# A change to a kernel

A Trainium2 kernel in raw Bass. Each change is traced through the code before it is run; then its result is given, and at the end why.

## The inputs

From the reference program:

~~~python
kernel_name = 'mk_seq_postln_d2_jaxref_r4_0a384d'
~~~

The reference program's inputs, by name, type and shape:

~~~text
L0_attn_x: float32 [4, 2048, 256]
L0_attn_qkv_w: float32 [768, 256]
L0_attn_out_w: float32 [256, 256]
L0_attn_hex_w: float32 [6, 256]
L0_attn_hamming_lambda_logit: float32 []
L0_attn_q6_w: float32 [6, 256]
L0_attn_transforms: float32 [7, 6, 6]
L0_attn_transform_weights: float32 [16, 7]
L0_attn_scale_logit: float32 []
L0_attn_sips_alpha: float32 [1]
L0_attn_sips_beta: float32 [1]
L0_ffn_kernel: float32 [256, 256]
L0_ffn_bias: float32 [256]
L0_ffn_a: float32 [256, 16]
L0_ffn_b: float32 [16, 256]
L1_attn_Wq: float32 [256, 256]
L1_attn_Wk: float32 [256, 256]
L1_attn_Wv: float32 [256, 256]
L1_attn_Wo: float32 [256, 256]
L1_ffn_W_r: float32 [256, 256]
L1_ffn_W_k: float32 [256, 256]
L1_ffn_W_v: float32 [256, 256]
L1_ffn_mu_r: float32 [256]
L1_ffn_mu_k: float32 [256]
~~~

## The kernel

This version passes the check below. Parts that the changes do not touch are left out, as marked.

~~~python
from contextlib import ExitStack
import concourse.bass as bass
from concourse import mybir
F32 = mybir.dt.float32
BF16 = mybir.dt.bfloat16
I32 = mybir.dt.int32
ACT = mybir.ActivationFunctionType
ALU = mybir.AluOpType
AX = mybir.AxisListType
B, T, D = 4, 2048, 256
H, HD = 16, 16
P = 128
DC = D // P
TG = 512
GB = T // TG
TT = TG // P
# ... lines 17 to 19 left out
NHQ = H // HQ
NF = 12
VW = 32
NS = 6
NPART = 3
QROWS = NS * HD
FROWS = NS * NF
MASKED = -1.0e30
# ... lines 28 to 31 left out
def wait(eng, sem, value, passed, apart=False):
    eng.wait_ge(sem, value)
    if apart or eng.engine in APART:
        eng.sem_inc(passed, 1)
class Count:
    CREDIT = 8
    def __init__(self, sem, passed, unit=1):
        self.sem, self.passed, self.unit = sem, passed, unit
    def start(self, eng):
        eng.sem_inc(self.sem, self.CREDIT * self.unit)
    def done(self, ins):
        ins.then_inc(self.sem, self.unit)
    def wait(self, eng, item, apart=False):
        wait(eng, self.sem, (item + (1 + self.CREDIT)) * self.unit, self.passed, apart)
class Stores:
    def __init__(self, sems, passed, n=1):
        self.sems, self.passed, self.unit = sems, passed, 16 * n
    def start(self, eng):
        for sem in self.sems:
            eng.sem_inc(sem, self.unit)
    def done(self, ins, slot):
        ins.then_inc(self.sems[slot], 16)
    def wait(self, eng, slot, use):
        wait(eng, self.sems[slot], (use + 2) * self.unit, self.passed)
# ... lines 56 to 64 left out
class Phase:
# ... lines 66 to 71 left out
    def sem(self, name):
        self.sems.append(self.nc.alloc_semaphore(f"{self.name}_{name}"))
# ... lines 74 to 77 left out
    def count(self, name, unit=1):
        return Count(self.sem(name), self.passed, unit)
    def stores(self, name, slots, n=1):
        return Stores([self.sem(f"{name}{i}") for i in range(slots)], self.passed, n)
def setup_phase(nc, kn, ins):
    with ExitStack() as ctx:
        ph = Phase(nc, ctx, "setup")
        loaded, done, exps, pe_done, pool_done = (ph.sem(n) for n in ("loaded", "done", "exps", "pe_done", "pool_done"))
        tw = ph.sb("tw", [NF, H, 7])
        tr = ph.sb("tr", [NF, 6, 7])
        mx = ph.sb("mx", [NF, H])
        sm = ph.sb("sm", [NF, H])
        prod = ph.sb("prod", [NF, H, 6, 7])
        mh = ph.sb("mh", [NF, H, 6])
        mag = ph.sb("mag", [NF, H, NF])
        rowabs = ph.sb("rowabs", [NF, H])
# ... lines 94 to 103 left out
        def _(sp):
# ... lines 105 to 113 left out
            for part in range(3):
                for half in range(B * H // 32):
# ... lines 116 to 130 left out
        def _(pe):
            pe.wait_ge(exps, 4)
            pe.matmul(kn["ps"][:, 0, 0:H], kn["ones"][0:NF, :], rowabs[:], start=True, stop=True).then_inc(pe_done, 1)
        @block.vector
        def _(dve):
# ... lines 136 to 138 left out
            ch.link(dve, dve.tensor_reduce(mx[:], tw[:], AX.X, ALU.max))
            dve.tensor_tensor(tw[:], tw[:], mx[:].unsqueeze(2).to_broadcast([NF, H, 7]), ALU.subtract).then_inc(exps, 1)
# ... lines 141 to 151 left out
            ch.link(dve, dve.tensor_reduce(sm[:], tw[:], AX.X, ALU.add))
            ch.link(dve, dve.reciprocal(sm[:], sm[:]))
            ch.link(dve, dve.tensor_tensor(tw[:], tw[:], sm[:].unsqueeze(2).to_broadcast([NF, H, 7]), ALU.mult))
            for h in range(H):
                ch.link(dve, dve.tensor_tensor(prod[:, h], tr[:], tw[:, h:h + 1, :].to_broadcast([NF, 6, 7]), ALU.mult))
            ch.link(dve, dve.tensor_reduce(mh[:], prod[:], AX.X, ALU.add))
            for h in range(H):
                ch.link(dve, dve.tensor_scalar(kn["C"][:, h, 0:6], kn["ident"][0:NF, 0:6], sc[0:NF, 6:7], None, ALU.mult))
            ch.link(dve, dve.tensor_scalar(kn["C"][:, :, 6:12], mh[:], sc[0:NF, 7:8], None, ALU.mult))
# ... lines 161 to 163 left out
            dve.tensor_reduce(rowabs[:], mag[:], AX.X, ALU.add).then_inc(exps, 1)
            dve.wait_ge(pe_done, 1)
            ch.link(dve, dve.tensor_reduce(bnd[:, 0:1], kn["ps"][:, 0, 0:H], AX.X, ALU.max))
# ... lines 167 to 184 left out
def project_phase(nc, kn, layer, w, x_d, NB=B):
    rope = layer == 1
    tiles = ([] if rope else [("g", 0)]) + [("q", 0), ("q", 1), ("k", 0), ("k", 1)] + ([] if rope else [("f", 0), ("f", 1)])
    NTL = len(tiles)
    NTB = GB * NTL
    N, NG = NB * NTB, NB * GB
    R = 4
    RP = 8 if rope else NTL
    rows_of = {"q": P, "k": P, "f": 96, "g": NF}
    V_AT = (NTL // 2 - 1, NTL - 1)
# ... lines 195 to 197 left out
    with ExitStack() as ctx:
# ... lines 199 to 211 left out
        wq_s, wk_s, wv_s = (ph.sb(n, [P, DC, D]) for n in ("wq", "wk", "wv"))
# ... lines 213 to 216 left out
        vs = ph.sb("vs", [P, 2, TT, H, VW])
# ... lines 218 to 224 left out
        else:
            w12_s, f12 = ph.sb("w12", [P, DC, NF]), ph.sb("f12", [NF, 2, TG])
        n_w = 16 * (5 if rope else 4)
        ps = kn["ps"]
        block = ctx.enter_context(nc.Block())
        def tile_of(J):
            G, j = divmod(J, NTL)
            kind, m = tiles[j]
# ... lines 233 to 244 left out
        def _(sp):
            for gq in range(GB):
                load_x(sp, 0, gq)
                if gq == 0:
                    for name, t in [("wq", wq_s), ("wk", wk_s), ("wv", wv_s)]:
# ... lines 250 to 253 left out
                    else:
                        sp.dma_start(w12_s[:], w["w12"]).then_inc(w_in, 16)
            v_out.start(sp)
            for J in range(N):
                G, b, gq, j, kind, m, n, r, rp = tile_of(J)
                low.wait(sp, J)
                if rope:
                    for q in range(NHQ):
                        row = G * D + q * (HQ * HD) + m * VW
                        sp.dma_start(kn[f"{kind}_d"][:, row:row + VW, :].rearrange("k r t -> r k t"),
                                     parts[q * VW:(q + 1) * VW, rp]).then_inc(parts_out[rp], 16)
                else:
                    per = {"g": NF, "f": H * NF}.get(kind, D)
# ... lines 267 to 269 left out
                if j == NTL - 1:
                    v_sb.wait(sp, G * 2 + 1)
                    for q in range(NHQ):
                        v_out.done(sp.dma_start(
                            kn["v_d"][b * NHQ + q, :, gq * TT:(gq + 1) * TT, :],
                            vs[:, gq % 2, :, q * HQ:(q + 1) * HQ, :].rearrange("p t h n -> p t (h n)")), gq % 2)
# ... lines 276 to 281 left out
            for J in range(N - RP, N):
# ... lines 283 to 286 left out
        def _(pool):
            for c in (low, rot):
                c.start(pool)
            for s in range(N + L_LOW):
                if rope and s < N:
# ... lines 292 to 302 left out
        def _(act):
            for c in (xt_sb, hi, v_sb, feat, sq):
                c.start(act)
            def v_half(G, half):
# ... lines 307 to 309 left out
                v_sb.done(act.activation(vs[:, G % 2, 2 * half:2 * half + 2, :, 0:HD],
                                         ps[:, VB].rearrange("p (t h d) -> p t h d", t=2, h=H), ACT.Copy))
# ... lines 312 to 316 left out
            def others(G, j):
                if j in V_AT:
                    v_half(G, V_AT.index(j))
# ... lines 320 to 324 left out
            for s in range(N + L_HI):
                if rope and 1 <= s <= N:
                    others(*divmod(s - 1, NTL))
                if s >= L_HI:
# ... lines 329 to 336 left out
                    elif kind == "g":
                        prj.wait(act, J)
                        feat.done(act.activation(f12[:, G % 2], ps[0:NF, PRJ0 + r], ACT.Tanh))
# ... lines 340 to 347 left out
        def _(pe):
# ... lines 349 to 351 left out
            def transposes(G):
                b, gq = divmod(G, GB)
# ... lines 354 to 361 left out
            for s in range(N + L_NORM):
                if s < N:
# ... lines 364 to 368 left out
                    elif j == 0:
# ... lines 370 to 377 left out
                    else:
                        for c in range(DC):
                            lhs = w12_s[:, c, :] if kind == "g" else (wq_s if kind == "q" else wk_s)[:, c, m * P:(m + 1) * P]
                            mm = pe.matmul(ps[0:n, PRJ0 + r], lhs, xt[:, u, c], start=c == 0, stop=c == DC - 1)
                    prj.done(mm)
                    if j in V_AT:
                        half = V_AT.index(j)
                        v_sb.wait(pe, G * 2 + half - 1)
                        for t in range(2 * half, 2 * half + 2):
                            for c in range(DC):
                                mm = pe.matmul(ps[:, VB, (t % 2) * D:(t % 2 + 1) * D], xt[:, u, c, t * P:(t + 1) * P], wv_s[:, c, :], start=c == 0, stop=c == DC - 1)
# ... lines 389 to 399 left out
        def _(dve):
            for c in (rest, mid, mul, nmax):
                c.start(dve)
            dve.memset(vs[:], 1.0).then_inc(ones_set, 1)
            if rope:
                dve.wait_ge(w_in, n_w)
            for s in range(N + max(L_MID, L_NORM + 1)):
                if rope and s < N and s % 2 == 1:
                    G, b, gq, *_ = tile_of(s)
                    cols = slice(gq * TG, (gq + 1) * TG)
                    prj.wait(dve, s)
                    for J in (s - 1, s):
# ... lines 412 to 415 left out
                        dve.tensor_tensor(qcos[:, r], ps[:, PRJ0 + r], cos_s[:, cols], ALU.mult)
                        mul.done(dve.tensor_tensor(qsin[:, r], ps[:, PRJ0 + other], sin_s[:, cols], ALU.mult))
                if L_REST <= s < N + L_REST:
# ... lines 419 to 424 left out
                if L_MID <= s < N + L_MID:
# ... lines 426 to 429 left out
                if rope and s > L_NORM and s % 2 == 0:
# ... lines 431 to 433 left out
                    nmax.done(dve.tensor_reduce(nrm[:, 0 if kind == "q" else 1, G:G + 1], ps[:, NORM], AX.X, ALU.max))
            if rope:
                nmax.wait(dve, N // 2 - 1)
                dve.tensor_reduce(top[:, 0:2], nrm[:], AX.X, ALU.max).then_inc(fold, 1)
# ... lines 438 to 443 left out
def load_stacks(eng, kn, layer, b, quad, c, st, sem, by_head=False):
    n = 0
    def load(stack, name, per, first, shared=False):
        nonlocal n
        wide = HQ * per
        at = b * (GB * per) + c * per if shared else b * (GB * NHQ * wide) + c * (NHQ * wide) + quad * wide
        for part in range(NPART):
# ... lines 451 to 453 left out
            src = src[:, bass.ds(at, per if shared else wide), :]
            for h in range(HQ if by_head and not shared else 1):
                if shared:
                    rows, dst = src.rearrange("s r t -> r s t"), into
                elif by_head:
# ... lines 459 to 461 left out
                if first:
                    rows = rows.to_broadcast([per, n_s, rows.shape[-1]])
                eng.dma_start(dst, rows).then_inc(sem, 16)
                n += 1
    load(st["k"], "k_d", HD, False)
    load(st["q"], "q_d", HD, True)
    if layer == 0:
        load(st["g"], "g_d", NF, False, shared=True)
        load(st["f"], "f_d", NF, True)
    return n
def even_steps():
    steps = []
    for g in range(GB):
        d = g * CB
        for kb in range(d):
            steps.append(([(g, kb, 0, 0, TG)], []))
            if kb == 0 and g % 2 == 1:
                steps.append(([(g - 1, d - 2, 2 * P, 0, 2 * P), (g, d + 2, 2 * P, 2 * P, 2 * P)], [0, 2 * P]))
        steps.append(([(g, d, 0, 0, TG)], [0]))
        steps.append(([(g, d + 3, 3 * P, 0, P), (g, d + 1, P, P, 3 * P)], [0, P]))
    return steps
def attend_phase(nc, kn, layer, w=None):
    steps = even_steps()
    NST = len(steps)
    ends = [[g for g in range(GB) if max(i for i, (ps_, _) in enumerate(steps) if any(p[0] == g for p in ps_)) == s] for s in range(NST)]
    kept_at = [sum(1 for _, m in steps[:s] if m) for s in range(NST)]
    N_SET = B * NHQ
    N = N_SET * NST
    NG = N_SET * GB
    ND = sum(1 for _, m in steps if m)
    R = 4
# ... lines 493 to 522 stand in the diff
        ones_in = ph.sem("ones_in")
        stacks_in = [ph.sem(f"stacks_in{u}") for u in range(QU)]
        qk = ph.count("qk")
        th = ph.count("th")
        ex = ph.count("ex")
        sc = ph.count("sc")
        pr = ph.count("pr")
        kept = ph.count("kept")
        pv = ph.count("pv")
        o_tr, o_rc, o_mul, o_n = (ph.count(n) for n in ("o_tr", "o_rc", "o_mul", "o_n"))
        padded = ph.sem("padded")
        o_out = ph.stores("o_out", 2, HQ)
        q_s = ph.sb("q", [SR, QU, HQ, TG], BF16)
        k_s = ph.sb("k", [SR, KU, HQ, TG], BF16)
        v_s = ph.sb("v", [P, KU, CB, HQ * VW])
        if layer == 0:
            f_s = ph.sb("f", [FR, QU, HQ, TG], BF16)
            g_s = ph.sb("g", [FR, KU, TG], BF16)
            tanh_s = ph.sb("tanh", [P, 2, HQ, TG])
        prob = ph.sb("prob", [P, R, HQ, TG])
        NTB = TG // VW
        ot_s, oq_s = (ph.sb(n, [P, 2, NTB, VW]) for n in ("ot", "oq"))
        rc_s = ph.sb("rc", [P, 2, NTB])
        on_s = ph.sb("on", [P, 2, TG])
        if layer == 0:
            w_in, x_in, ones_set = ph.sem("w_in"), [ph.sem(f"x_in{u}") for u in range(2)], ph.sem("ones_set")
            bg_ps, bg_ev = ph.count("bg_ps"), ph.count("bg_ev")
            hi, rest, mid, low = (ph.count(n) for n in ("hi", "rest", "mid", "low"))
            parts_out, v_out = ph.stores("parts_out", 2), ph.stores("v_out", 2, NHQ)
            wq_s, wk_s, wv_s = (ph.sb(n, [P, DC, D]) for n in ("wq", "wk", "wv"))
            w12_s = ph.sb("w12", [P, DC, NF])
            xt_s = ph.sb("xt", [P, 2, DC, TG])
            f12 = ph.sb("f12", [NF, 2, TG])
            raw = ph.sb("raw", [P, 2, TG])
            rem = ph.sb("rem", [P, TG])
            parts = ph.sb("parts", [P, 2, 3, TG], BF16)
            vs = ph.sb("vs", [P, 2, 2, H, VW])
        ps = kn["ps"]
        N_LOAD = NPART * (4 if layer == 0 else 2) + 2
        block = ctx.enter_context(nc.Block())
        def at(S):
            it, s = divmod(S, NST)
            return (it, s) + steps[s]
        def blocks(t, masked):
            first, step = masked[0], masked[1] - masked[0] if len(masked) > 1 else P
            return t[..., first:first + step * len(masked)].rearrange("... (m n) -> ... m n", n=step)[..., 0:P]
        @block.sync
        def _(sp):
            def load(n):
                it, c = divmod(n, GB)
                qu, ku, sem = n % QU, n % KU, stacks_in[n % QU]
                st = {"q": q_s[:, qu], "k": k_s[:, ku]}
                if layer == 0:
                    st.update(f=f_s[:, qu], g=g_s[:, ku])
                done = load_stacks(sp, kn, layer, it // NHQ, it % NHQ, c, st, sem)
                shift = st["f"][FROWS:FROWS + 3] if layer == 0 else st["q"][QROWS:QROWS + 3]
                sp.dma_start(shift, kn["shift_d"][:, it * HQ:(it + 1) * HQ, c * TG:(c + 1) * TG]).then_inc(sem, 16)
                sp.dma_start(v_s[:, ku], kn["v_d"][it, :, c * CB:(c + 1) * CB, :]).then_inc(sem, 16)
                assert done + 2 == N_LOAD
            def load_x(X):
# ... lines 583 to 590 stand in the diff
                        at_kb = gq * CB + 2 * m
                        v_out.done(sp.dma_start(kn["v_d"][b * NHQ + q, :, at_kb:at_kb + 2, :],
                                                vs[:, m, :, q * HQ:(q + 1) * HQ, :].rearrange("p t h n -> p t (h n)")), m)
                    if m == 1 and X + 2 < NX:
                        load_x(X + 2)
                else:
                    low.wait(sp, tile)
                    per = {"g": NF, "f": H * NF}.get(kind, D)
                    row = b * (GB * per) + gq * per + m * n
                    parts_out.done(sp.dma_start(kn[f"{kind}_d"][:, row:row + n, :].rearrange("k r t -> r k t"), parts[0:n, tile % 2]), tile % 2)
            def projected(X):
                for tile in (X * NTL + NTL - 2, X * NTL + NTL - 1):
                    parts_out.wait(sp, tile % 2, tile // 2)
                for m in range(2):
                    v_out.wait(sp, m, X)
            def store_o(n):
                it, g = divmod(n, GB)
                o_n.wait(sp, n)
                for h in range(HQ):
                    row = it * HQ * HD + h * HD
                    o_out.done(sp.dma_start(kn["o_d"][row:row + HD, g * TG:(g + 1) * TG], on_s[VW * h:VW * h + HD, n % 2]), n % 2)
            o_out.start(sp)
            if layer == 0:
                parts_out.start(sp)
                v_out.start(sp)
                sp.dma_start(g_s[FROWS:FROWS + 3], kn["ones_d"][:, 0:KU * TG].rearrange("p (u t) -> p u t", u=KU)).then_inc(ones_in, 16)
            else:
                sp.dma_start(k_s[QROWS:QROWS + 3], kn["ones_d"][:, 0:KU * HQ * TG].rearrange("p (u h t) -> p u h t", u=KU, h=HQ)).then_inc(ones_in, 16)
            for n in range(QU):
                load(n)
                if layer == 0 and n == 0:
                    for name, t in (("wq", wq_s), ("wk", wk_s), ("wv", wv_s), ("w12", w12_s)):
# ... lines 623 to 629 stand in the diff
                        n = it * GB + g
                        if n + QU < NG:
                            o_tr.wait(sp, n)
                            b = (n + QU) // (GB * NHQ)
                            if layer == 0 and b > 0 and (n + QU) // GB % NHQ == 0:
                                projected((b - 1) * GB + (n + QU) % GB)
# ... lines 636 to 643 stand in the diff
                o_out.wait(sp, u, NG // 2 - 1)
        @block.tensor
        def _(pe):
# ... lines 647 to 680 stand in the diff
                    n = it * GB + pieces[0][0]
                    pe.wait_ge(stacks_in[n % QU], (n // QU + 1) * (16 * N_LOAD))
                if layer == 1:
                    pr.wait(pe, 2 * S + pair - 3)
                elif pair == 0:
                    th.wait(pe, S - 1)
                for h in (2 * pair, 2 * pair + 1):
                    bank = QK0 + (h if layer == 0 else 2 * ((2 * S + pair) % 3) + h % 2)
                    for g, kb, q0, col, w in pieces:
                        n, c = it * GB + g, it * GB + kb // CB
                        keys = k_s[:, c % KU, h, (kb % CB) * P:(kb % CB + 1) * P]
                        mm = pe.matmul(ps[:, bank, col:col + w], keys, q_s[:, n % QU, h, q0:q0 + w], start=True, stop=True)
                if layer == 1 or pair == 1:
                    qk.done(mm)
            def extra(S, h):
                it, _, pieces, masked = at(S)
                sc.wait(pe, S * HQ + h - 2)
                for g, kb, q0, col, w in pieces:
                    n, c = it * GB + g, it * GB + kb // CB
                    mm = pe.matmul(ps[:, E0 + h % 2, col:col + w], g_s[:, c % KU, (kb % CB) * P:(kb % CB + 1) * P], f_s[:, n % QU, h, q0:q0 + w], start=True, stop=not masked)
                    if masked:
                        mm = pe.matmul(ps[:, E0 + h % 2, col:col + P], kn["identb"][:], kn["mask_kq"][:], start=False, stop=True)
                ex.done(mm)
            def weigh(S):
                it, s, pieces, masked = at(S)
                if layer == 0:
                    pr.wait(pe, S)
                elif masked:
                    kept.wait(pe, (it * ND + kept_at[s]) * 2 + 1)
                else:
                    pr.wait(pe, S * 2 + 1)
                for g, kb, q0, col, w in pieces:
                    n, c = it * GB + g, it * GB + kb // CB
                    if kb == 0:
                        o_tr.wait(pe, n - 2)
                        X = it - 1 if g == 0 else it
                        if g in ahead and 0 <= X < NX:
                            bg_ev.wait(pe, X * NU + ahead[g])
                    for h in range(HQ):
                        mm = pe.matmul(ps[VW * h:VW * (h + 1), O0 + n % 2, q0:q0 + w], v_s[:, c % KU, kb % CB, h * VW:(h + 1) * VW], prob[:, S % R, h, col:col + w], start=kb == 0, stop=g in ends[s] and (g, kb) == [p[:2] for p in pieces if p[0] == g][-1])
                pv.done(mm)
            scores(0, 0)
            scores(0, 1)
            for S in range(N + LAG):
                if layer == 1 and S + 1 < N:
                    scores(S + 1, 0)
                if S >= LAG:
                    weigh(S - LAG)
# ... lines 729 to 749 stand in the diff
                        low.wait(act, tile - 2 * NTL)
                    bg_ev.done(act.activation(f12[:, X % 2], ps[0:NF, bank], ACT.Tanh))
            for S in range(N + 1):
                if S < N:
                    if layer == 0:
                        qk.wait(act, S)
                        sc.wait(act, (S - 2) * HQ + HQ - 1)
                        th.done(act.activation(tanh_s[:, S % 2], ps[:, QK0:QK0 + HQ], ACT.Tanh, scale=kn["rbeta"][:, 0:1]))
                    else:
                        for pair in range(2):
                            qk.wait(act, S * 2 + pair)
                            bank = QK0 + 2 * ((2 * S + pair) % 3)
                            pv.wait(act, S - R)
                            pr.done(act.activation(prob[:, S % R, 2 * pair:2 * pair + 2], ps[:, bank:bank + 2], ACT.Exp, scale=float(HD) ** -0.5))
                if S > 0 and unit_at(S - 1) is not None:
                    feature(unit_at(S - 1))
                if S > 0 and layer == 0:
                    sc.wait(act, (S - 1) * HQ + HQ - 1)
                    pr.done(act.activation(prob[:, (S - 1) % R], prob[:, (S - 1) % R], ACT.Exp))
        @block.vector
        def _(dve):
            for c in (sc, o_tr, o_rc, o_mul, o_n, kept) + ((bg_ev,) if layer == 0 else ()):
                c.start(dve)
            dve.memset(oq_s[:], 0.0).then_inc(padded, 1)
            dve.wait_ge(padded, 1)
            if layer == 0:
# ... lines 776 to 790 stand in the diff
                    if part == 0:
                        pv.wait(dve, S)
                        o_mul.wait(dve, G - 2)
                        o_tr.done(dve.transpose(ot_s[:, v].rearrange("p b n -> p (b n)"), ps[:, O0 + v]))
                    elif part == 1:
                        o_tr.wait(dve, G)
                        o_rc.done(dve.reciprocal(rc_s[:, v], ot_s[:, v, :, HD]))
                    elif part == 2:
                        o_rc.wait(dve, G)
                        o_n.wait(dve, G - 2)
                        o_mul.done(dve.tensor_tensor(oq_s[:, v, :, 0:HD], ot_s[:, v, :, 0:HD], rc_s[:, v].unsqueeze(2).to_broadcast([P, NTB, HD]), ALU.mult))
                    else:
                        o_mul.wait(dve, G)
                        o_out.wait(dve, v, G // 2 - 1)
                        o_n.done(dve.transpose(on_s[:, v], oq_s[:, v].rearrange("p b n -> p (b n)")))
                del due[:count]
            def diagonal(S):
                masked = at(S)[3]
                for pair in range(2):
                    pr.wait(dve, S * 2 + pair)
                    block = blocks(prob[:, S % R, 2 * pair:2 * pair + 2], masked)
# ... lines 812 to 821 stand in the diff
                    sc.done(dve.scalar_tensor_tensor(prob[:, S % R, h], tanh_s[:, S % 2, h], kn["alpha"][:, 0:1],
                                                     ps[:, E0 + h % 2], ALU.mult, ALU.add))
            due = []
            for S in range(N + LAG + 1):
                if S > LAG:
                    it, s, *_ = at(S - LAG - 1)
                    due += [(S - LAG - 1, it * GB + g, part) for g in ends[s] for part in range(4)]
                if S < N and layer == 0:
                    sums(S, due)
                else:
                    if S < N and at(S)[3]:
                        diagonal(S)
                    normalise(due, len(due))
            assert not due
        if layer == 0:
            @block.gpsimd
            def _(pool):
# ... lines 839 to 846 stand in the diff
                    bg_ev.wait(pool, j)
                    parts_out.wait(pool, u, tile // 2 - 1)
                    hi.done(pool.tensor_copy(parts[0:n, u, 0], src))
                    hi.wait(pool, tile)
                    low.wait(pool, tile - 1)
                    rest.done(pool.tensor_tensor(rem[0:n], src, parts[0:n, u, 0], ALU.subtract))
                    rest.wait(pool, tile)
                    mid.done(pool.tensor_copy(parts[0:n, u, 1], rem[0:n]))
                    mid.wait(pool, tile)
                    low.done(pool.tensor_tensor(parts[0:n, u, 2], rem[0:n], parts[0:n, u, 1], ALU.subtract))
def row_max_phase(nc, kn, layer, w=None):
    SR, FR = QROWS, FROWS
    with ExitStack() as ctx:
        ph = Phase(nc, ctx, f"max{layer}")
        stacks_in, qk, th, sc, mx, nm, tp, out = (ph.sem(n) for n in ("stacks_in", "qk", "th", "sc", "mx", "nm", "tp", "out"))
        st = {"q": ph.sb("q", [SR, HQ, T], BF16), "k": ph.sb("k", [SR, HQ, T], BF16)}
        if layer == 0:
            st["f"], st["g"] = ph.sb("f", [FR, HQ, T], BF16), ph.sb("g", [FR, T], BF16)
        tanh_s = ph.sb("tanh", [P, TG])
        score = ph.sb("score", [P, TG])
        cmax = ph.sb("cmax", [P, GB])
        nmax = ph.sb("nmax", [P, HQ * KB])
        parts = ph.sb("parts", [HQ * KB, 3, P], BF16)
        rem = ph.sb("rem", [HQ * KB, P])
        flag = ph.sb("flag", [P, 1], I32)
        flagged = ph.sem("flagged")
        tiles = [("g", 0), ("q", 0), ("q", 1), ("k", 0), ("k", 1), ("f", 0), ("f", 1)] if layer == 0 else []
        NTL = len(tiles)
        NTB = GB * NTL
        rows_of = {"q": P, "k": P, "f": 96, "g": NF}
        if layer == 0:
            w_in, x_in, tile_ps, feat, split, tile_out = (ph.sem(n) for n in ("w_in", "x_in", "tile_ps", "feat", "split", "tile_out"))
            wq_s, wk_s = (ph.sb(n, [P, DC, D]) for n in ("wq", "wk"))
            w12_s, f12 = ph.sb("w12", [P, DC, NF]), ph.sb("f12", [NF, TG])
            xt_s = ph.sb("xt", [P, DC, TG])
            tparts = ph.sb("tparts", [P, 3, TG], BF16)
            trem = ph.sb("trem", [P, TG])
        ps = kn["ps"]
# ... lines 885 to 895 left out
        def _(sp):
            wide = sp.value_load(flag[0:1, 0:1], min_val=0, max_val=1)
            with sp.If(wide == 1):
                if layer == 0:
                    for name, t in (("wq", wq_s), ("wk", wk_s), ("w12", w12_s)):
                        sp.dma_start(t[:], w[name]).then_inc(w_in, 16)
                    with sp.Fori(0, B - 1) as b:
                        for gq in range(GB):
                            J0 = b * NTB + gq * NTL
                            wait(sp, split, J0 * 4 + 1, ph.passed)
                            sp.dma_start(xt_s[:], w["xt"][:, :, bass.ds((b + 1) * T + gq * TG, TG)]).then_inc(x_in, 16)
                            for t, (kind, m) in enumerate(tiles):
                                n, per = rows_of[kind], {"g": NF, "f": H * NF}.get(kind, D)
                                row = (b + 1) * (GB * per) + gq * per + m * n
                                wait(sp, split, (J0 + t) * 4 + 5, ph.passed)
                                sp.dma_start(kn[f"{kind}_d"][:, bass.ds(row, n), :].rearrange("k r t -> r k t"), tparts[0:n]).then_inc(tile_out, 16)
                    wait(sp, tile_out, (B - 1) * NTB * 16 + 16, ph.passed)
                with sp.Fori(0, B) as b:
                    with sp.Fori(0, NHQ) as quad:
                        it = b * NHQ + quad
                        wait(sp, nm, it + 1, ph.passed)
                        for c in range(GB):
                            cols = slice(c * TG, (c + 1) * TG)
                            load_stacks(sp, kn, layer, b, quad, c, {n: t[:, :, cols] if n != "g" else t[:, cols] for n, t in st.items()}, stacks_in, by_head=True)
# ... lines 920 to 924 left out
        def _(pe):
            wide = pe.value_load(flag[0:1, 0:1], min_val=0, max_val=1)
            with pe.If(wide == 1):
                if layer == 0:
                    pe.wait_ge(w_in, 48)
                    with pe.Fori(0, B - 1) as b:
                        for gq in range(GB):
                            pe.wait_ge(x_in, (b * GB + gq + 1) * 16)
                            for t, (kind, m) in enumerate(tiles):
                                n, J = rows_of[kind], b * NTB + gq * NTL + t
                                pe.wait_ge(split, J * 4 + 1)
                                if kind == "f":
                                    mm = pe.matmul(ps[0:n, 3], kn["Cq"][:].rearrange("p q e h -> p (q e h)")[:, m * n:(m + 1) * n], f12[:], start=True, stop=True)
                                else:
                                    for c in range(DC):
                                        lhs = w12_s[:, c, :] if kind == "g" else (wq_s if kind == "q" else wk_s)[:, c, m * P:(m + 1) * P]
                                        mm = pe.matmul(ps[0:n, 3], lhs, xt_s[:, c], start=c == 0, stop=c == DC - 1)
                                mm.then_inc(tile_ps, 1)
                with pe.Fori(0, B * NHQ) as it:
                    pe.wait_ge(stacks_in, (it + 1) * (16 * N_LOAD))
                    for n, (h, qb, c, w) in enumerate(chunks):
# ... lines 946 to 961 left out
        def _(act):
            wide = act.value_load(flag[0:1, 0:1], min_val=0, max_val=1)
            with act.If(wide == 1):
                if layer == 0:
                    with act.Fori(0, B - 1) as b:
                        for gq in range(GB):
                            act.wait_ge(tile_ps, b * NTB + gq * NTL + 1)
                            act.activation(f12[:], ps[0:NF, 3], ACT.Tanh).then_inc(feat, 1)
                    with act.Fori(0, B * NHQ) as it:
                        for n, (h, qb, c, w) in enumerate(chunks):
# ... lines 972 to 977 left out
        def _(dve):
            wide = dve.value_load(flag[0:1, 0:1], min_val=0, max_val=1)
            with dve.If(wide == 1):
                if layer == 0:
                    dve.sem_inc(split, 1)
                    dve.sem_inc(tile_out, 16)
                    with dve.Fori(0, B - 1) as b:
                        for gq in range(GB):
                            for t, (kind, m) in enumerate(tiles):
                                n, J = rows_of[kind], b * NTB + gq * NTL + t
# ... lines 988 to 992 left out
                                dve.tensor_copy(tparts[0:n, 0], src).then_inc(split, 1)
                                dve.wait_ge(split, J * 4 + 2)
                                dve.tensor_tensor(trem[0:n], src, tparts[0:n, 0], ALU.subtract).then_inc(split, 1)
                                dve.wait_ge(split, J * 4 + 3)
                                dve.tensor_copy(tparts[0:n, 1], trem[0:n]).then_inc(split, 1)
                                dve.wait_ge(split, J * 4 + 4)
                                dve.tensor_tensor(tparts[0:n, 2], trem[0:n], tparts[0:n, 1], ALU.subtract).then_inc(split, 1)
                dve.sem_inc(mx, 1)
                dve.sem_inc(nm, 1)
                with dve.Fori(0, B * NHQ) as it:
                    n_row = 0
                    for n, (h, qb, c, w) in enumerate(chunks):
# ... lines 1005 to 1012 left out
                        dve.tensor_reduce(cmax[:, c:c + 1], src, AX.X, ALU.max).then_inc(mx, 1)
                        dve.wait_ge(mx, it * NCH + n + 2)
                        if c == qb // (TG // P):
                            row = h * KB + qb
                            dve.tensor_reduce(nmax[:, row:row + 1], cmax[:, 0:c + 1], AX.X, ALU.max).then_inc(sc, 1)
# ... lines 1018 to 1030 left out
class Norm:
    def __init__(self, ph, name, slots=2):
        self.slots = slots
        self.st = ph.sb(f"{name}_st", [P, slots, TT, 6])
        self.mv = ph.sb(f"{name}_mv", [P, slots, TT, 2])
        self.sd = ph.sb(f"{name}_sd", [P, slots, TT])
        self.rs = ph.sb(f"{name}_rs", [P, slots, TT])
        self.nb = ph.sb(f"{name}_nb", [P, slots, TT])
        self.stats, self.agg, self.root, self.inv, self.shift, self.out = (
            ph.count(f"{name}_{n}") for n in ("stats", "agg", "root", "inv", "shift", "out"))
    def start(self, dve=None, act=None):
        for eng, counts in ((dve, (self.stats, self.agg, self.inv, self.shift, self.out)), (act, (self.root,))):
            if eng is not None:
                for c in counts:
                    c.start(eng)
    def take(self, dve, g, u, rows, wait_row):
        self.out.wait(dve, g - self.slots)
# ... lines 1048 to 1051 left out
        self.stats.wait(dve, g, apart=True)
# ... lines 1053 to 1073 left out
def over_groups(eng, order, do):
    ahead = 3
    for at in range(B * GB + ahead):
        for step in order:
            g = at - int(step[0])
            if 0 <= g < B * GB:
                do(step[1:], g // GB, g % GB, g)
def middle_phase(nc, kn, w, x_d, out_d):
    NG, N = B * GB, 4 * B * GB
    QU, R, RP = 3, 4, 8
    Y, XT, PRJ, VB, NORM = 0, 2, 4, 6, 7
    with ExitStack() as ctx:
# ... lines 1086 to 1105 left out
        vs = ph.sb("vs", [P, 2, TT, H, VW])
        nrm, top = ph.sb("nrm", [P, 2, NG]), ph.sb("top", [P, 8])
        ps = kn["ps"]
# ... lines 1109 to 1113 left out
        def halves(t):
            return [slice(0, 2), slice(2, 4)][t]
# ... lines 1116 to 1119 left out
        def _(sp):
            def load(g):
                b, gq = divmod(g, GB)
                sp.dma_start(o_s[:, g % QU], kn["o_d"][b * D:(b + 1) * D, gq * TG:(gq + 1) * TG].rearrange("(c p) t -> p c t", p=P)).then_inc(o_in[g % QU], 16)
                sp.dma_start(xs[:, g % QU], rows(x_d, g)).then_inc(x_in[g % QU], 16)
            def store(J):
                g, (kind, m) = J // 4, (("q", 0), ("q", 1), ("k", 0), ("k", 1))[J % 4]
                low.wait(sp, J)
                for q in range(NHQ):
                    row = g * D + q * (HQ * HD) + m * VW
# ... lines 1130 to 1143 left out
            for i in range(NG + 3):
# ... lines 1145 to 1156 left out
                if has(i - 2):
                    g = i - 2
                    v_sb.wait(sp, g * 2 + 1)
                    for q in range(NHQ):
                        v_out.done(sp.dma_start(
                            kn["v_d"][g // GB * NHQ + q, :, g % GB * TT:(g % GB + 1) * TT, :],
                            vs[:, g % 2, :, q * HQ:(q + 1) * HQ, :].rearrange("p t h n -> p t (h n)")), g % 2)
            for J in range(N - RP, N):
# ... lines 1165 to 1169 left out
        def _(pe):
            for c in (y1, t1_ps, y2, t2_ps, prj, v_ps, norm):
                c.start(pe)
            def token_rows(bank, lhs, rhs, half):
                for t in range(2 * half, 2 * half + 2):
                    for c in range(DC):
                        mm = pe.matmul(ps[:, bank, (t % 2) * D:(t % 2 + 1) * D], lhs[:, c, t * P:(t + 1) * P], rhs[:, c, :], start=c == 0, stop=c == DC - 1)
# ... lines 1177 to 1184 left out
            def project(J):
                g, kind, m = J // 4, wq if J % 4 < 2 else wk, J % 2
                mul.wait(pe, J // 2 * 2 - 1)
                for c in range(DC):
                    mm = pe.matmul(ps[:, PRJ + m], kind[:, c, m * P:(m + 1) * P], xt2[:, g % 2, c], start=c == 0, stop=c == DC - 1)
                prj.done(mm)
# ... lines 1191 to 1201 left out
            for i in range(NG + 3):
                g = i - 2
                if has(g):
# ... lines 1205 to 1207 left out
                    project(4 * g)
                    project(4 * g + 1)
# ... lines 1210 to 1222 left out
                if has(g):
                    project(4 * g + 2)
# ... lines 1225 to 1230 left out
                if has(g):
                    project(4 * g + 3)
# ... lines 1233 to 1242 left out
        def _(act):
# ... lines 1244 to 1261 left out
            def values(g, half):
# ... lines 1263 to 1265 left out
                v_sb.done(act.activation(vs[:, g % 2, 2 * half:2 * half + 2, :, 0:HD],
                                         ps[:, VB].rearrange("p (t h d) -> p t h d", t=2, h=H), ACT.Copy))
# ... lines 1268 to 1310 left out
        def _(dve):
# ... lines 1312 to 1315 left out
            dve.memset(vs[:], 1.0).then_inc(ones_set, 1)
            def turn(J):
                g, r, m = J // 4, J % R, J % 2
                cols = slice(g % GB * TG, (g % GB + 1) * TG)
# ... lines 1320 to 1324 left out
                dve.tensor_tensor(qcos[:, r], ps[:, PRJ + m], cos_s[:, cols], ALU.mult)
                mul.done(dve.tensor_tensor(qsin[:, r], ps[:, PRJ + 1 - m], sin_s[:, cols], ALU.mult))
# ... lines 1327 to 1330 left out
            def largest(g, which):
                norm.wait(dve, g * 2 + which)
                nmax.done(dve.tensor_reduce(nrm[:, which, g:g + 1], ps[:, NORM], AX.X, ALU.max))
# ... lines 1334 to 1377 left out
            dve.tensor_reduce(top[:, 0:2], nrm[:], AX.X, ALU.max).then_inc(fold, 1)
# ... lines 1379 to 1416 left out
def post1_phase(nc, kn, w, x_d, out_d):
    NG, QU = B * GB, 4
    Y1, XT0, RB, KV = 0, 2, 4, 6
    with ExitStack() as ctx:
# ... lines 1421 to 1444 left out
        ps = kn["ps"]
# ... lines 1446 to 1450 left out
        def two(half):
            return slice(2 * half, 2 * half + 2)
        @block.sync
        def _(sp):
            def load(g):
                b, gq = divmod(g, GB)
# ... lines 1457 to 1476 left out
        def _(pe):
            for c in (y1, xt_ps, k_ps, r_ps, v_ps):
                c.start(pe)
            def token_rows(bank, lhs, rhs, half):
                for t in range(2 * half, 2 * half + 2):
                    for c in range(DC):
                        mm = pe.matmul(ps[:, bank, (t % 2) * D:(t % 2 + 1) * D], lhs[:, c, t * P:(t + 1) * P], rhs[:, c, :], start=c == 0, stop=c == DC - 1)
# ... lines 1484 to 1549 left out
        def _(dve):
# ... lines 1551 to 1556 left out
            def mixed(which, done, before, last, g):
                for c in range(DC):
                    xt_sb.wait(dve, g * DC + c)
                    before.wait(dve, g * DC + c)
                    last()
# ... lines 1562 to 1619 left out
def two_blocks(nc, a, out):
    with ExitStack() as ctx:
# ... lines 1622 to 1625 left out
        kn = {
            "ps": ctx.enter_context(nc.psum_tensor("ps", [P, 8, TG], F32)),
# ... lines 1628 to 1630 left out
            "C": sb("C", [NF, H, NF]), "Cq": sb("Cq", [NF, NHQ, NF, HQ]), "w4": sb("w4", [P, DC, D]),
            "alpha": sb("alpha", [P, 1]), "rbeta": sb("rbeta", [P, 1]), "wide": sb("wide", [P, 2]), "eps": sb("eps", [P, 1]),
            "q_d": dram("q_parts", [3, B * GB * D, TG], BF16), "k_d": dram("k_parts", [3, B * GB * D, TG], BF16),
            "f_d": dram("f_parts", [3, B * GB * H * NF, TG], BF16), "g_d": dram("g_parts", [3, B * GB * NF, TG], BF16),
            "v_d": dram("v_ones", [B * NHQ, P, KB, HQ * VW]), "shift_d": dram("shift", [3, B * H, T], BF16),
# ... lines 1636 to 1640 left out
        with nc.Block() as block:
            @block.sync
            def _(sp):
                for i, name in enumerate(("ident", "ones", "keep")):
                    sp.dma_start(kn[name][:], a["consts"][i]).then_inc(const_in, 16)
                for i, name in enumerate(("identb", "headsum", "mask_kq", "mask_qk")):
# ... lines 1647 to 1664 left out
def kernel(**inputs):
# ... lines 1666 to 1676 left out
    behind = _np.where(r[:, None] > r[None, :], MASKED, 0.0).astype(_np.float32)
    inv_freq = _np.float32(1.0) / _np.power(_np.float32(10000.0), _np.arange(0, HD, 2, dtype=_np.float32) / _np.float32(HD))
# ... lines 1679 to 1682 left out
    def halves(a):
        return a.reshape(NHQ, HQ, 2, HD // 2, D).transpose(2, 0, 3, 1, 4).reshape(D, D)
    def by_row(a):
        return a.reshape(NHQ, HQ, HD, D).transpose(0, 2, 1, 3).reshape(D, D)
# ... lines 1687 to 1689 left out
    arrays = {
        "consts": _np.stack([eye, _np.ones((P, P), _np.float32), keep]),
        "constsb": _np.stack([eye, headsum, behind, behind.T]).astype(_md.bfloat16),
# ... lines 1693 to 1699 left out
        "tw": spread(x["L0_attn_transform_weights"], NF),
# ... lines 1701 to 1714 left out
~~~

## The check

Each version is built for the chip and then run in the instruction-level simulator with its race detector on. The run must end, and the outputs must be finite and agree with the reference within bounds. A version can fail by a data race, a semaphore race, a deadlock, NaN or inf, wrong values, a read of memory that it has not written, or a refusal by the build. The simulator fills memory that was never written with NaN and refuses most reads of bytes that still belong to an earlier tile.

## Change 1, to the kernel above

~~~diff
--- before.py
+++ after.py
@@ -493,30 +493,23 @@
     LAG = 2
     QU, KU = 3, 6
     QK0, E0, O0 = 0, 4, 6
-    tiles = [("g", 0), ("q", 0), ("q", 1), ("k", 0), ("k", 1), ("f", 0), ("f", 1)]
+    tiles = [("g", 0), ("q", 0), ("k", 0), ("f", 0), ("f", 1), ("q", 1), ("k", 1)]
     NTL = len(tiles)
-    kinds = tiles + [("v", 0), ("v", 1)]
-    NU = len(kinds)
     NX = (B - 1) * GB if layer == 0 else 0
-    plan = ["9a 9b", "12a 12b 12b 13a", "13b 14a 14b 15a", "15b 16a 16b 19a", "24a 24b 24b 25a", "25b 26a", "26b 27a", "27b 28a 28b 29a", "29b 30a 30b 31a"]
-    slots = {}
-    for u, places in enumerate(plan):
-        places = places.split()
-        for i, p in enumerate(places):
-            slots.setdefault(p, []).append((u, i, i == len(places) - 1))
-    bank_of = {u: O0 + (1 if 1 <= u <= 3 else 0) for u in range(NU)}
-    behind = {0: 0, 1: 1, 4: 2}
-    ahead = {2: 0, 3: 3, 0: 8}
-    def pieces(S, place):
+    plan = [("g", 0, None, 9), ("q", 0, 0, 12), ("q", 0, 1, 13), ("k", 0, 0, 14), ("k", 0, 1, 15), ("f", 0, None, 16), ("f", 1, None, 19),
+            ("q", 1, 0, 24), ("q", 1, 1, 25), ("k", 1, 0, 26), ("k", 1, 1, 27), ("v", 0, 0, 28), ("v", 0, 1, 29), ("v", 1, 0, 30), ("v", 1, 1, 31)]
+    NU = len(plan)
+    slots = {at_step: u for u, (_, _, _, at_step) in enumerate(plan)}
+    behind = {0: 0, 1: 1, 7: 2}
+    ahead = {2: 0, 3: 6, 0: 14}
+    def unit_at(S):
         it, s = divmod(S, NST)
-        return [(it * NU + u, i, last) for u, i, last in slots.get(f"{s}{place}", [])] if 0 <= it < NX else []
-    def unit_at(S):
-        ended = [j for j, i, last in pieces(S, "a") + pieces(S, "b") if last]
-        return ended[0] if ended else None
+        return it * NU + slots[s] if 0 <= it < NX and s in slots else None
     def unit(j):
         X, u = divmod(j, NU)
-        kind, m = kinds[u]
-        return X, kind, m, X * NTL + u, {"q": P, "k": P, "f": 96, "g": NF, "v": P}[kind], bank_of[u]
+        kind, m, half, _ = plan[u]
+        tile = X * NTL + tiles.index((kind, m)) if kind != "v" else None
+        return X, kind, m, half, tile, {"q": P, "k": P, "f": 96, "g": NF, "v": P}[kind], O0 + (1 if 1 <= u <= 6 else 0)
     SR, FR = (QROWS, FROWS + 3) if layer == 0 else (QROWS + 3, 0)
     with ExitStack() as ctx:
         ph = Phase(nc, ctx, f"att{layer}")
@@ -583,8 +576,10 @@
                 b, gq = X // GB + 1, X % GB
                 sp.dma_start(xt_s[:, X % 2], w["xt"][:, :, b * T + gq * TG:b * T + (gq + 1) * TG]).then_inc(x_in[X % 2], 16)
             def store_unit(j):
-                X, kind, m, tile, n, bank = unit(j)
+                X, kind, m, half, tile, n, bank = unit(j)
                 b, gq = X // GB + 1, X % GB
+                if half == 0:
+                    return
                 if kind == "v":
                     bg_ev.wait(sp, j)
                     for q in range(NHQ):
@@ -623,7 +618,8 @@
                         sp.dma_start(t[:], w[name]).then_inc(w_in, 16)
                     load_x(0)
                     load_x(1)
-            for S in range(N + 8):
+            BACK = 14 if layer == 0 else 7
+            for S in range(N + BACK):
                 if 4 <= S < N + 4:
                     it, s, *_ = at(S - 4)
                     for g in ends[s]:
@@ -636,8 +632,8 @@
                             load(n + QU)
                 if 5 <= S < N + 5 and unit_at(S - 5) is not None:
                     store_unit(unit_at(S - 5))
-                if 7 <= S < N + 7:
-                    it, s, *_ = at(S - 7)
+                if S >= BACK:
+                    it, s, *_ = at(S - BACK)
                     for g in ends[s]:
                         store_o(it * GB + g)
             for u in range(2):
@@ -647,34 +643,36 @@
             for c in (qk, ex, pv) + ((bg_ps,) if layer == 0 else ()):
                 c.start(pe)
             pe.wait_ge(ones_in, 16)
-            def project(j, i, done):
-                X, kind, m, tile, n, bank = unit(j)
+            def project(j, i):
+                X, kind, m, half, tile, n, bank = unit(j)
                 if i == 0:
                     if j == 0:
                         pe.wait_ge(w_in, 64)
                     if kind == "g":
                         pe.wait_ge(x_in[X % 2], 16 * (X // 2 + 1))
-                    bg_ev.wait(pe, j - 1)
                     if j % NU in behind:
+                        bg_ev.wait(pe, j - 1)
                         o_tr.wait(pe, X * GB + behind[j % NU])
-                half, c = divmod(i, DC)
-                cols = slice(half * D, (half + 1) * D)
+                    else:
+                        bg_ev.wait(pe, j - 2)
                 if kind == "f":
+                    bg_ev.wait(pe, j - 1 if i or m else j - 2)
                     cols = slice(i * D, (i + 1) * D)
                     mm = pe.matmul(ps[0:n, bank, cols], kn["Cq"][:].rearrange("p q e h -> p (q e h)")[:, m * n:(m + 1) * n], f12[:, X % 2, cols], start=True, stop=True)
                 elif kind == "g":
-                    mm = pe.matmul(ps[0:n, bank], w12_s[:, c, :], xt_s[:, X % 2, c], start=c == 0, stop=c == DC - 1)
-                elif kind == "v":
-                    at_t = slice((2 * m + half) * P, (2 * m + half + 1) * P)
-                    mm = pe.matmul(ps[:, bank, cols], xt_s[:, X % 2, c, at_t], wv_s[:, c, :], start=c == 0, stop=c == DC - 1)
+                    mm = pe.matmul(ps[0:n, bank], w12_s[:, i, :], xt_s[:, X % 2, i], start=i == 0, stop=i == DC - 1)
                 else:
-                    lhs = (wq_s if kind == "q" else wk_s)[:, c, m * P:(m + 1) * P]
-                    mm = pe.matmul(ps[0:n, bank, cols], lhs, xt_s[:, X % 2, c, cols], start=c == 0, stop=c == DC - 1)
-                if done:
+                    cols = slice(half * D, (half + 1) * D)
+                    if kind == "v":
+                        lhs, rhs = xt_s[:, X % 2, i, (2 * m + half) * P:(2 * m + half + 1) * P], wv_s[:, i, :]
+                    else:
+                        lhs, rhs = (wq_s if kind == "q" else wk_s)[:, i, m * P:(m + 1) * P], xt_s[:, X % 2, i, cols]
+                    mm = pe.matmul(ps[0:n, bank, cols], lhs, rhs, start=i == 0, stop=i == DC - 1)
+                if i == 1:
                     bg_ps.done(mm)
-            def pieces_at(S, place):
-                for j, i, last in pieces(S, place):
-                    project(j, i, last)
+            def piece(S, i):
+                if unit_at(S) is not None:
+                    project(unit_at(S), i)
             def scores(S, pair):
                 it, _, pieces, _ = at(S)
                 if pieces[0][1] == 0 and pair == 0:
@@ -729,21 +727,21 @@
                 if layer == 0 and S < N:
                     extra(S, 0)
                     extra(S, 1)
-                    pieces_at(S, "a")
+                    piece(S, 0)
                     if S + 1 < N:
                         scores(S + 1, 0)
                 if S + 1 < N:
                     scores(S + 1, 1)
                 if layer == 0 and S < N:
                     extra(S, 2)
-                    pieces_at(S, "b")
+                    piece(S, 1)
                     extra(S, 3)
         @block.scalar
         def _(act):
             for c in (th, pr):
                 c.start(act)
             def feature(j):
-                X, kind, m, tile, n, bank = unit(j)
+                X, kind, m, half, tile, n, bank = unit(j)
                 if kind == "g":
                     bg_ps.wait(act, j)
                     if X >= 2:
@@ -776,15 +774,16 @@
                 dve.memset(vs[:], 1.0).then_inc(ones_set, 1)
                 dve.wait_ge(ones_set, 1)
             def evict(j):
-                X, kind, m, tile, n, bank = unit(j)
+                X, kind, m, half, tile, n, bank = unit(j)
+                cols = slice(None) if half is None else slice(half * D, (half + 1) * D)
                 if kind == "v":
                     bg_ps.wait(dve, j)
                     v_out.wait(dve, m, X - 1)
-                    bg_ev.done(dve.tensor_copy(vs[:, m, :, :, 0:HD], ps[:, bank].rearrange("p (t h d) -> p t h d", t=2, h=H)))
+                    bg_ev.done(dve.tensor_copy(vs[:, m, half, :, 0:HD], ps[:, bank, cols].rearrange("p (h d) -> p h d", h=H)))
                 elif kind != "g":
                     bg_ps.wait(dve, j)
                     low.wait(dve, tile - 2)
-                    bg_ev.done(dve.tensor_copy(raw[0:n, tile % 2], ps[0:n, bank]))
+                    bg_ev.done(dve.tensor_copy(raw[0:n, tile % 2, cols], ps[0:n, bank, cols]))
             def normalise(due, count):
                 for S, G, part in due[:count]:
                     v = G % 2
@@ -812,10 +811,13 @@
                     kept.done(dve.tensor_tensor(block, block, kn["keep"][:].unsqueeze(1).unsqueeze(1).to_broadcast([P, 2, len(masked), P]), ALU.min))
             def sums(S, due):
                 pv.wait(dve, S - R)
+                copied = unit_at(S - 1) if S > 0 else None
+                if copied is not None and unit(copied)[1] == "g":
+                    copied = None
                 for h in range(HQ):
-                    if h == 0 and unit_at(S) is not None:
-                        evict(unit_at(S))
-                    if h == 2:
+                    if h == 0 and copied is not None:
+                        evict(copied)
+                    if h == 2 and copied is None:
                         normalise(due, 1)
                     th.wait(dve, S)
                     ex.wait(dve, S * HQ + h)
@@ -839,8 +841,8 @@
                 for c in (hi, rest, mid, low):
                     c.start(pool)
                 for j in range(NX * NU):
-                    X, kind, m, tile, n, bank = unit(j)
-                    if kind == "v":
+                    X, kind, m, half, tile, n, bank = unit(j)
+                    if kind == "v" or half == 0:
                         continue
                     u = tile % 2
                     src = f12[:, X % 2] if kind == "g" else raw[0:n, u]
~~~

### Trace

1. Hunks in order.
 - `tiles` is reordered. `plan` now lists 15 units (q, k and v in halves of D=256 columns), with one step each. `slots`, `behind`, `ahead`, `unit_at` and `unit` follow. Banks are O0=6 and 7.
 - `store_unit` skips half 0.
 - `BACK` is 14 in layer 0, which touches `store_o`, `on_s` and `o_out`.
 - `project` waits `bg_ev` at j-2 except in `behind` units, and has its own wait for "f". `piece(S, i)` places two matmuls per unit.
 - `feature` only unpacks one more value.
 - `evict` copies one half of a q, k or v unit into `vs` or `raw`.
 - `sums` evicts `unit_at(S - 1)` and skips `normalise` in those steps.
 - Pool skips half 0.

2. The step list, by hand, taking CB as 4 (its definition is left out; the pieces fit it). g=0 gives steps 0 and 1; g=1 gives 2 to 8 with the pair step at 3; g=2 gives 9 to 18; g=3 gives 19 to 33 with the pair step at 20. NST=34. Ends: g0 at 3, g1 at 8, g2 at 20, g3 at 33. `weigh` runs LAG=2 later. Bank 6 is therefore written for g0 at S=2..5 and for g2 at S=11..22. Bank 7 is written for g1 at S=4..10 and for g3 from S=21.

3. Do units sit in a free accumulator bank? Unit 0 (bank 6, S=9) waits `o_tr` for X*4+0, and `weigh(9)` waits `bg_ev` of unit 0. Units 1 to 6 (bank 7, S=12..19) start after `o_tr` X*4+1, and `weigh(19)` at S=21 waits unit 6. Units 7 to 14 (bank 6, S=24..31) start after `o_tr` X*4+2, and the next set's g=0 waits unit 14 with X=it-1. Against `weigh`, the tables `behind` and `ahead` cover both sides.

4. Are neighbouring units kept apart from each other's eviction? Unit 1 is ("q",0,0), step 12, bank 7, columns 0 to 255. Unit 2 is ("q",0,1), step 13, bank 7, columns 256 to 511. PE at S=13 runs `extra(13, 0)`, which waits sc item 50 (S=12, h=2), then `extra(13, 1)`, which waits sc item 51 (S=12, h=3), then `piece(13, 0)`. Unit 2 is not in `behind`, so it runs `bg_ev.wait(pe, j - 2)`, that is unit 0, long done.

5. The other side: DVE enters `sums(13)` after sc item 51. Its `copied` is `unit_at(12)`, unit 1. At h==0 it runs `evict`: `bg_ps.wait(dve, j)` for unit 1 is met by PE's S=12 work, then `tensor_copy(raw[..cols], ps[0:n, bank, cols])` reads bank 7, columns 0 to 255, partitions 0 to 127. Both engines are released by the same sc item 51, and then PE writes bank 7 while DVE reads bank 7.

6. Does anything else order them? The first PE wait on an sc item after that eviction is in `extra(13, 2)`, which asks for item 52, and it comes after `piece(13, 0)`. `scores(14, ...)` waits `th` on ScalarE, and it too comes after that piece. On DVE, `low.wait(dve, tile - 2)` concerns Pool, not PE. No line orders unit 2's first matmul after unit 1's copy.

7. Do disjoint columns excuse it? The Trainium skill's PSUM page says that two engines on one bank and one 32-partition quadrant at once collide even at disjoint columns, raising PSUM_COLLISION with reads damaged. Here both use all four quadrants. The removed line `bg_ev.wait(pe, j - 1)` kept the pair apart. The rest follow the same pattern: units 3 and 4, f0's first piece (`j - 2` when i and m are 0), and 8 to 14 in bank 6. The middle case of unit 11 at S=28 writes bank 6 columns 0 to 255 while DVE evicts unit 10 from columns 256 to 511.

8. Are the column bytes themselves safe? Unit 3 reuses columns 0 to 255 and waits unit 1's eviction. The "f" second half waits j-1, and f1 waits j-1 from its first piece. `start=True` clears only has_written bits, and the other half's sum is already complete. So values stay right if a bank conflict is ignored.

9. Could `bg_ev`, incremented by ScalarE for "g" and by DVE otherwise, be met out of order? Units 0 and 1 both take the `behind` branch with j-1, so the "g" increment has no outstanding neighbour. The rest are DVE's alone and come in its queue order. This holds.

10. Normalisation and stores: g1's parts run at S=11, 12, 18 and 19; g2's at 23, 24, 33 and 34; g3's at 36 to 39. SP's `store_o` runs at s+14: 17, 22, 34 and 47, so g2's wait meets DVE at S=34. Nothing DVE needs by then is issued later by SP. For G's part 3 the store of G-2 is earlier (g2's part at 34 against g0's store at 17). After S=N the final branch empties `due`. No cycle appears.

11. Layout and tile order: Pool visits g, q0, k0, f0, f1, q1, k1, matching `tiles`, so `low` counts agree with tile numbers. `projected` waits on the last two tiles, one per slot. The load for set 16's fourth group falls at SP step 41 of set 3's frame, after `store_unit` at 36. `vs[:, m, half, :, 0:HD]` is [P,16,16], matching 256 columns.

12. Weighing: slots, counts and shapes hold, and no hang is seen. The one fault is the unordered PE write beside DVE's read in one PSUM bank, present in every set with X below 12, the first at step 13 of set 0. A detector that works from ordering would see it whatever the timing. The forecast is a data race of the bank-conflict kind; the remaining doubt is whether the detector judges by bank or by bytes.

Verdict before the run: it fails with a data race (chance of passing: 14 in 100).

### Result

The version failed with a data race.

~~~text
PsumBankConflict: PSUM bank conflict (core 0): PE WRITE(ps) and the earlier DVE READ(ps) both use PSUM bank 7, partitions 0-31, and nothing orders them: the earlier instruction is DVE instruction #190 and engine PE is only synchronized with DVE instructions through #189.
Prior Instruction I-23994 : DVE TensorCopy wait:S[att0_low]>=8 out=[dt.float32@att0_raw_set+512:[[1024, 128], [1, 256]]] in=[dt.float32@ps_set+3584:[[4096, 128], [1, 256]]]  update:S[att0_bg_ev]++1
Current Instruction I-8590 :  PE Matmult wait:S[att0_bg_ev]>=9 out=[dt.float32@ps_set+3840:[[4096, 128], [1, 256]]] in=[dt.float32@att0_xt_set+256:[[2048, 128], [1, 256]], dt.float32@att0_wq_set:[[512, 128], [1, 128]]] start_tensor_calc=True stop_tensor_calc=False tile_size=(128, 128) tile_position=(0, 0) 
~~~

## Trying a fix

Steps 4 to 7 found it: the message's DVE copy reads bank 7 from 3584 (unit 1), PE writes from 3840 (unit 2), and the PE wait `>=9` counts only unit 0. PE must wait for unit `j - 1` in the `else` branch, which also serves the later same-bank neighbours.

~~~diff
--- before.py
+++ after.py
@@ -655,5 +655,5 @@
                         o_tr.wait(pe, X * GB + behind[j % NU])
                     else:
-                        bg_ev.wait(pe, j - 2)
+                        bg_ev.wait(pe, j - 1)
                 if kind == "f":
                     bg_ev.wait(pe, j - 1 if i or m else j - 2)
~~~

Every unit's first matmul, f0's included, now follows the previous unit's eviction, whatever the columns. The new risk is a cycle: PE in step S waits for a copy at the head of `sums(S)`. That copy needs only the preceding unit's `bg_ps`, an older `pv`, and older Pool or store work, none issued behind this wait. The half-bank split and deferred copies remain. A hidden fault elsewhere in the longer store delay is the main doubt. Chance of passing: 88 in 100.

The patched version passed the check.

The run confirms that the `j - 1` wait removes the reported conflict without a deadlock; the patched version was not run on a chip. It cures the fault: the units in that branch share a bank with their predecessor. It gives up PE filling one half while DVE still copies the other. The f0 wait for `j - 2` remains, now covered by the new wait, so no other place needs mending.

## Why change 1 failed

The deciding rule is per bank and 32-partition quadrant, not per byte, as the Trainium skill's PSUM page has it. Before the change, the wait on the preceding unit stood at every unit's first piece, and so covered neighbours in one bank.

A chip could be harmed: by that page overlapping accesses raise an error and damage reads. Whether they overlap in time here is not run.

The trace in hindsight. The forecast of a data race was right, and steps 4, 6 and 7 decided it.

Step 5: "Both engines are released by the same sc item 51" is false for DVE. Its copy follows that instruction in its own queue and waits only on `pv`, `bg_ps` and `low`.

Step 11: "set 16's fourth group" is false. `N_SET` is 16, so sets end at 15; n+QU=19 is set 4's fourth group. SP steps 41 and 36 hold.

Step 2 took CB as 4, and steps 4 to 6 and the set count above take HQ as 4, with both definitions left out; the printed `extra(S, 0)` to `extra(S, 3)` fit HQ as 4.

The first result settles step 12's doubt: for two engines in PSUM, the detector judges by bank and 32-partition quadrant, not by bytes. The patched version passed, so the added order left no cycle and no second fault showed.

To carry over. When a wait between two engines that use one PSUM bank is loosened, as here between column halves, check order between engines per bank and 32-partition quadrant, not per column.
